# A change to a kernel

A Trainium2 kernel in raw Bass. Each change is traced through the code before it is run; then its result is given, and at the end why.

## The inputs

The reference program's inputs, by name, type and shape:

~~~text
x: float32 [4, 128, 128]
ctx_1024: float32 [4, 2048, 128]
mask_BxSxS2_bk1: bool [4, 128, 2048]
L0_xattn_Wq: float32 [128, 128]
L0_xattn_bq: float32 [128]
L0_xattn_Wk: float32 [128, 128]
L0_xattn_bk: float32 [128]
L0_xattn_Wv: float32 [128, 128]
L0_xattn_bv: float32 [128]
L0_xattn_Wo: float32 [128, 128]
L0_xattn_bo: float32 [128]
L0_attn_rms_w: float32 [128]
L0_attn_in_proj_w: float32 [128, 800]
L0_attn_in_proj_b: float32 [800]
L0_attn_conv_w: float32 [256, 4]
L0_attn_conv_b: float32 [256]
L0_attn_gate_w: float32 [256, 112]
L0_attn_gate_b: float32 [112]
L0_attn_log_dt_scale: float32 [16]
L0_attn_Q_w: float32 [256, 256]
L0_attn_readout_w: float32 [32, 256]
L0_attn_out_w: float32 [256, 128]
L0_attn_gn_w: float32 [256]
L0_attn_gn_b: float32 [256]
L0_attn_D_param: float32 [256]
L0_ffn_kernel: float32 [128, 128]
L0_ffn_bias: float32 [128]
L0_ffn_a: float32 [128, 16]
L0_ffn_b: float32 [16, 128]
~~~

## The kernel

This version passes the check below. Parts that the changes do not touch are left out, as marked.

~~~python
from contextlib import ExitStack
import concourse.bass as bass
from concourse import mybir
ALU = mybir.AluOpType
ACT = mybir.ActivationFunctionType
F32 = mybir.dt.float32
BF16 = mybir.dt.bfloat16
U8 = mybir.dt.uint8
U16 = mybir.dt.uint16
I32 = mybir.dt.int32
AX = mybir.AxisListType
P = 128
NB = 4
S = 128
DM = 128
NK = 2048
H = 16
DH = DM // H
BLK = 512
KT = BLK // P
TOK = NB * S
DI = 256
HD = DI // H
C = 4
NC = S // C
NPAIR = C * (C - 1) // 2
BIG = 1.0e30
SCALE = float(DH) ** -0.5
EPS_LN = 1e-5
EPS_RMS = 1e-6
GN = 16
LN2 = 0.6931471805599453
ONES_PAIR = 1.0 + 0x3F80 / 2.0 ** 23
NBLK = NK // BLK
UNITS = 2 * KT
ALL_MASKED = NB * (NK - BLK) // 2 * 0x0101
K_LEVEL = [0, 1, 2, 0, 1, 0]
Q_LEVEL = [0, 0, 0, 1, 1, 2]
NTERM = len(K_LEVEL)
MROW = NTERM * DH
VEC = {n: i for i, n in enumerate(
    ["bq", "bk", "rms", "xg_b0", "xg_b1", "k_b0", "k_b1", "z_b0", "z_b1", "v_b"]
    + [f"cw{i}{j}" for i in range(2) for j in range(4)]
    + ["cb0", "cb1", "gn_w0", "gn_w1", "gn_b0", "gn_b1", "d0", "d1", "gate_b", "log_dt", "freq", "sgn",
       "eps_ln", "eps_both", "root_shift", "norm_floor", "norm_eps", "one"])}
NVEC = len(VEC)
def perceiver_kernel(nc, x, ctx_t, mask, wq, wk, wv, wo, vec, rows, ident, avg, heads, w_in, w_gate, w_q, w_read,
                     w_out, ffn_w, ffn_at, ffn_b, out):
    ctx = ExitStack()
    with ctx:
        def sb(name, shape, dt=F32):
            return ctx.enter_context(nc.sbuf_tensor(name, shape, dt))
        def pb(name, shape, dt=F32):
            return ctx.enter_context(nc.psum_tensor(name, shape, dt))
        def sem(name):
            return ctx.enter_context(nc.semaphore(name))
        scratch = nc.dram_tensor("scratch", [2 * DI + 2 * H + 9 * H, TOK], F32, kind="Internal").ap()
        ROW_K, ROW_Q, ROW_V, ROW_G = 0, DI, 2 * DI, 2 * DI + 2 * H
        ROW_N = ROW_G + 7 * H
# ... lines 60 to 70 left out
        heads_sb = sb("heads_sb", [P, 2, H])
# ... lines 72 to 83 left out
        mv = sb("mv", [P, NB, 2])
        lnv = sb("lnv", [P, NB])
        rstd = sb("rstd", [P, NB])
        xn = sb("xn", [P, NB, DM])
        xn_t = sb("xn_t", [P, TOK])
        xb = sb("xb", [P, NB, DM])
        q_f = sb("q_f", [P, TOK])
# ... lines 91 to 112 left out
        def chain_view(stack, half):
            flat = stack[:, :, :].rearrange("p h k -> p (h k)").bitcast(F32)
            return flat[:, 2048 * half:2048 * (half + 1)]
# ... lines 116 to 123 left out
        SLOT = C + 1
        NS = (NC + 1) * SLOT
# ... lines 126 to 128 left out
        def carve(n):
            at[0] += n
            return flat2[:, at[0] - n:at[0]]
# ... lines 132 to 139 left out
        squares = chain_view(k_stack[3], 0).rearrange("p (i t) -> p i t", i=4)
# ... lines 141 to 145 left out
        rq2 = sb("rq2", [P, NB])
# ... lines 147 to 163 left out
        knorm_rows = k_r[0:H, :]
        qnorm_rows = q_split[:, :, :].rearrange("p l t -> p (l t)").bitcast(F32)[0:H, 0:TOK]
        g_rows = q_r[0:7 * H, :]
        v_own, v_swap = v_flat[:, 0:S], v_flat[:, S:2 * S]
        sig_bc, sig_br = pair(v_flat, 1), pair(v_flat, 2)
# ... lines 169 to 175 left out
        T = dict(zip(names, room))
        ab, ee, uu, lnu, corr, sp = (pair(v_flat, 3 + i) for i in range(6))
# ... lines 178 to 185 left out
        gdm = sb("gdm", [P, 8])
        gdv = sb("gdv", [P, 8])
        gln = sb("gln", [P, 8])
        grs = sb("grs", [P, 8])
        gsc = sb("gsc", [P, 8])
        gbi = sb("gbi", [P, 8])
        yn = sigc
# ... lines 193 to 212 left out
        SA = [pb(f"SA{i}", [P, BLK]) for i in range(2)]
        SB = [pb(f"SB{i}", [P, 2, BLK]) for i in range(2)]
        MI = pb("MI", [P, BLK])
        OT = pb("OT", [P, BLK])
# ... lines 217 to 222 left out
        dve_early = sem("dve_early")
# ... lines 224 to 230 left out
        ln_var = sem("ln_var")
# ... lines 232 to 263 left out
        act_done = sem("act_done")
# ... lines 265 to 269 left out
        kp_copied = sem("kp_copied")
        vp_done = sem("vp_done")
        vp_copied = sem("vp_copied")
# ... lines 273 to 295 left out
        c1_done = sem("c1_done")
# ... lines 297 to 301 left out
        gv_done = sem("gv_done")
        grs_done = sem("grs_done")
# ... lines 304 to 319 left out
        mm_g = sem("mm_g")
# ... lines 321 to 332 left out
        g_maskset = sem("g_maskset")
        g_q = sem("g_q")
        bank_set = sem("bank_set")
        norm_copied = sem("norm_copied")
        norm_stored = sem("norm_stored")
        norm_loaded = sem("norm_loaded")
        squared = sem("squared")
        pool_done = sem("pool_done")
        phasors_done = sem("phasors_done")
        prefix_done = sem("prefix_done")
        fades_done = sem("fades_done")
        rq_done = sem("rq_done")
        rk_done = sem("rk_done")
        turn_done = sem("turn_done")
        chunks_done = sem("chunks_done")
        pool_retrieved = sem("pool_retrieved")
        norms_summed = sem("norms_summed")
# ... lines 350 to 355 left out
        def col(name, n=P):
            return vec_sb[0:n, VEC[name]:VEC[name] + 1]
# ... lines 358 to 361 left out
        DVE_CHUNKS = 4
        POOL_CHUNKS = [(0, 8), (8, 8), (16, 8), (24, NC - DVE_CHUNKS - 24)]
# ... lines 364 to 381 left out
        def _(sp):
# ... lines 383 to 435 left out
            for s in range(2):
                sp.dma_start(v_own[64 * s:64 * (s + 1), :], v_src[s]).then_inc(v_loaded, 16)
                sp.dma_start(v_swap[64 * s:64 * (s + 1), :], v_src[1 - s]).then_inc(v_loaded, 16)
            sp.wait_ge(gate_copied, 1)
            sp.dma_start(scratch[ROW_G:ROW_G + 7 * H, :], g_rows).then_inc(g_stored, 16)
            sp.wait_ge(g_stored, 16)
            for s in range(2):
                sp.dma_start(g_ch[64 * s:64 * (s + 1), :, :],
                             scratch[ROW_G:ROW_G + 7 * H, :].rearrange("(h g) (b t) -> b h g t", g=7, b=NB))\
                    .then_inc(g_loaded, 16)
            for rows_of, row, copied, store, load, dst in (
                    (knorm_rows, ROW_N, norm_copied, norm_stored, norm_loaded, T["nk"]),
                    (qnorm_rows, ROW_N + H, norm_copied, norm_stored, norm_loaded, T["nq"])):
                nth = 1 if dst is T["nk"] else 2
                sp.wait_ge(copied, nth)
                sp.dma_start(scratch[row:row + H, :], rows_of).then_inc(store, 16)
                sp.wait_ge(store, 16 * nth)
                for s in range(2):
                    sp.dma_start(dst[64 * s:64 * (s + 1), :],
                                 scratch[row:row + H, :].rearrange("h (b t) -> b h t", b=NB)).then_inc(load, 16)
            sp.wait_ge(qp_copied, 2)
            sp.dma_start(scratch[ROW_Q:ROW_Q + DI, :].rearrange("(i p) t -> p i t", i=2), kq_rows[:, 2:4, :])\
                .then_inc(q_stored, 16)
            sp.wait_ge(q_stored, 16)
            for s in range(2):
                sp.dma_start(q_ch[64 * s:64 * (s + 1), :],
                             scratch[ROW_Q:ROW_Q + DI, :].rearrange("(h d) (b t) -> b h d t", d=HD, b=NB))\
                    .then_inc(q_loaded, 16)
            sp.wait_ge(res_done, 1)
            sp.dma_start(out.rearrange("b s d -> s b d"), res[:, :, :]).then_inc(stored, 16)
            sp.wait_ge(stored, 16)
        @block.gpsimd
        def _(pool):
# ... lines 469 to 490 left out
            G = nc.gpsimd
# ... lines 492 to 508 left out
            def run(ins):
                pool_n[0] += 1
                ins.then_inc(pool_done, 1)
            def settle():
                pool.wait_ge(pool_done, pool_n[0])
            def twist(re, im, dst, src, by, p0, p1):
                run(G.tensor_tensor(p0, src, by[0], ALU.mult))
                run(G.tensor_tensor(p1, src, by[1], ALU.mult))
                settle()
                run(G.tensor_tensor(re(dst), re(p0), im(p1), ALU.subtract))
                run(G.tensor_tensor(im(dst), im(p0), re(p1), ALU.add))
# ... lines 520 to 523 left out
            for r, off in enumerate((1, 2)):
                X, Y = inside[r % 2], inside[1 - r % 2]
# ... lines 526 to 535 left out
            while off < NC:
                X, Y = tot[r % 2], tot[1 - r % 2]
# ... lines 538 to 553 left out
                G.tensor_tensor(bank_c[:, 0:HD, 0:NC, 1 + j], kc[:, :, :, j],
                                fade_to_end.rearrange("p c o -> p o c").to_broadcast([P, HD, NC]), ALU.mult)\
                    .then_inc(bank_set, 1)
            pool.wait_ge(rq_done, 1)
            run(G.tensor_tensor(T["gq"][:, :], T["rq"][:, :], sig_bc[:, 1, :], ALU.mult))
            settle()
            G.tensor_tensor(T["t5"][:, :], T["gq"][:, :], ph[1][:, 0, :], ALU.mult).then_inc(turn_done, 1)
            G.tensor_tensor(T["t6"][:, :], T["gq"][:, :], ph[1][:, 1, :], ALU.mult).then_inc(turn_done, 1)
# ... lines 562 to 570 left out
        def _(act):
# ... lines 572 to 579 left out
            def k_evac(b):
                act.wait_ge(k_done, b + 1)
                src = SB[b // 2][:, b % 2, :]
                nc.scalar.activation(k_f[:, b, :], src, ACT.Identity, bias=col("bk")).then_inc(k_copied, 1)
                nc.scalar.activation(k_split[:, b, 0, :], src, ACT.Identity, bias=col("bk")).then_inc(k_copied, 1)
# ... lines 585 to 600 left out
            def v_evac(b):
                act.wait_ge(v_done, b + 1)
                nc.scalar.activation(v_ones[:, b, :, :, 0:DH],
                                     SB[b // 2][:, b % 2, :].rearrange("p (t h d) -> p t h d", t=KT, h=H), ACT.Copy)\
                    .then_inc(v_copied, 1)
# ... lines 606 to 608 left out
            def m_evac(b):
                act.wait_ge(mT_done, b + 1)
                nc.scalar.activation(m_t[:, b, :], MI[0:3 * H, 0:S // 2].bitcast(BF16), ACT.Copy).then_inc(mT_copied, 1)
            def m_stack(b):
                act.wait_ge(mT_copied, b + 1)
                act.dma_start(q_stack[MROW:MROW + 3, :, S * b:S * (b + 1)], m_t[:, b, :]).then_inc(m_stacked, 16)
# ... lines 615 to 664 left out
            def root_recip(dst, tmp, src, eps, ready, value, done, scale=1.0):
                act.wait_ge(ready, value)
                n = act_n[0] = act_n[0] + 1
                nc.scalar.activation(tmp, src, ACT.Ln, bias=eps, scale=scale).then_inc(act_done, 1)
                act.wait_ge(act_done, n)
                nc.scalar.activation(dst, tmp, ACT.Exp, scale=-0.5).then_inc(done, 1)
# ... lines 671 to 683 left out
            act.wait_ge(vp_done, 1)
            nc.scalar.activation(v_rows, SA[0][0:2 * H, :], ACT.Identity, bias=col("v_b", 2 * H)).then_inc(vp_copied, 1)
            for i in range(2):
                act.wait_ge(conv_done, i + 1)
                nc.scalar.activation(sigc[:, i, :], conv[:, i, :], ACT.Sigmoid).then_inc(sigc_done, 1)
            for i in range(2):
                act.wait_ge(z_done, i + 1)
                nc.scalar.activation(sigz[:, i, :], (SA[1], OT)[i][:, :], ACT.Sigmoid, bias=col(f"z_b{i}"))\
                    .then_inc(sigz_done, 1)
            act.wait_ge(gate_done, 1)
            nc.scalar.activation(g_rows, MI[0:7 * H, :], ACT.Identity, bias=col("gate_b", 7 * H)).then_inc(gate_copied, 1)
            for i in range(2):
                act.wait_ge(qp_done, i + 1)
                nc.scalar.activation(kq_rows[:, 2 + i, :], SB[0][:, i, :], ACT.Copy).then_inc(qp_copied, 1)
            for i, src in enumerate((SB[1][0:H, 0, :], SA[0][0:H, :])):
                act.wait_ge(norms_summed, i + 1)
                nc.scalar.activation((knorm_rows, qnorm_rows)[i], src, ACT.Copy).then_inc(norm_copied, 1)
            act.wait_ge(g_loaded, 32)
            nc.scalar.activation(sig_om[:, :], g_ch[:, 1, :], ACT.Sigmoid, scale=2.0).then_inc(sig_g, 1)
            nc.scalar.activation(sig_bc[:, :, :], g_ch[:, 2:4, :], ACT.Sigmoid).then_inc(sig_g, 1)
            nc.scalar.activation(sig_br[:, :, :], g_ch[:, 5:7, :], ACT.Sigmoid).then_inc(sig_g, 1)
            act.preload_act_table_set("natural_log_exp_and_others")
            nc.scalar.activation(ab[:, :, :], g_ch[:, 0:5:4, :], ACT.Abs).then_inc(abs_done, 1)
            act.wait_ge(abs_done, 1)
            nc.scalar.activation(ee[:, :, :], ab[:, :, :], ACT.Exp, scale=-1.0).then_inc(exp_g, 1)
            nc.scalar.activation(elds[:, :], col("log_dt"), ACT.Exp).then_inc(exp_g, 1)
            act.wait_ge(u_done, 1)
            nc.scalar.activation(lnu[:, :, :], uu[:, :, :], ACT.Ln).then_inc(ln_g, 1)
            def norm_recip(dst, tmp, src):
                nc.scalar.activation(tmp, src, ACT.Ln, scale=2.0 ** 30, bias=col("norm_floor")).then_inc(act_done, 1)
                for func, kw in ((ACT.Exp, dict(scale=0.5, bias=col("root_shift"))), (ACT.Ln, dict(bias=col("norm_eps")))):
                    act_n[0] += 1
                    act.wait_ge(act_done, act_n[0])
                    nc.scalar.activation(tmp, tmp, func, **kw).then_inc(act_done, 1)
                act_n[0] += 1
                act.wait_ge(act_done, act_n[0])
                return nc.scalar.activation(dst, tmp, ACT.Exp, scale=-1.0)
            act.wait_ge(ratio_done, 1)
            nc.scalar.activation(T["lr"][:, :], T["ratio"][:, :], ACT.Ln).then_inc(ln_g, 1)
            act.wait_ge(nsq_done, 1)
            n = act_n[0] = act_n[0] + 1
            nc.scalar.activation(T["lnsq"][:, :], T["nsq"][:, :], ACT.Ln).then_inc(act_done, 1)
            act.wait_ge(act_done, n)
            nc.scalar.activation(T["yy"][:, :], T["lnsq"][:, :], ACT.Exp, scale=-0.5).then_inc(mm_g, 1)
            act.wait_ge(ell_done, 1)
            nc.scalar.activation(T["mm"][:, :], T["ell"][:, :], ACT.Exp).then_inc(mm_g, 1)
            nc.scalar.activation(T["m2"][:, :], T["ell"][:, :], ACT.Exp, scale=2.0).then_inc(mm_g, 1)
            act.wait_ge(norm_loaded, 64)
            norm_recip(T["rk"][:, :], T["lnk"][:, :], T["nk"][:, :]).then_inc(rk_done, 1)
            act.wait_ge(c1_done, 1)
            n = act_n[0] = act_n[0] + 1
            nc.scalar.activation(T["l1"][:, :], T["c1"][:, :], ACT.Ln).then_inc(act_done, 1)
            act.wait_ge(act_done, n)
            nc.scalar.activation(T["rt"][:, :], T["l1"][:, :], ACT.Exp, scale=0.5).then_inc(mm_g, 1)
            act.wait_ge(norm_loaded, 64)
            norm_recip(T["rq"][:, :], T["lnq"][:, :], T["nq"][:, :]).then_inc(rq_done, 1)
            root_recip(grs[:, :], gln[:, :], MI[:, 8:16], col("eps_ln"), gv_done, 1, grs_done)
            for i in range(2):
                act.wait_ge(gbi_done, i + 1)
                for b in range(NB):
                    j = NB * i + b
                    nc.scalar.activation(yn[:, i, S * b:S * (b + 1)], SB[0][:, i, S * b:S * (b + 1)], ACT.Identity,
                                         scale=gsc[:, j:j + 1], bias=gbi[:, j:j + 1]).then_inc(yn_done, 1)
            root_recip(rstd[:, :], lnv[:, :], mv[:, :, 1], col("eps_ln"), ln_var, 3, ln_rstd)
            act.wait_ge(xnT_done, 3)
            nc.scalar.activation(xn_t[:, :], MI[:, :], ACT.Copy).then_inc(xnT_copied, 1)
        @block.vector
        def _(dve):
            count = [0]
            dve_done = dve_early
            def step(ins):
                count[0] += 1
                ins.then_inc(dve_done, 1)
            def link(ins):
                step(ins)
                dve.wait_ge(dve_done, count[0])
            nc.vector.memset(OT[:, :], 0.0).then_inc(ot_zeroed, 1)
            k0_filler = k_stack[0][:, :, :].rearrange("p h k -> p (h k)").bitcast(F32)
            nc.vector.memset(k0_filler[:, 0:1024], ONES_PAIR).then_inc(kst0_filled, 1)
            dve.wait_ge(s_x, 16)
            for b in range(NB):
                step(nc.vector.bn_stats(stats[:, b, :], x_sb[:, b, :]))
            dve.wait_ge(dve_done, count[0])
            for b in range(NB):
                last = nc.vector.bn_aggr(mv[:, b, :], stats[:, b, :])
                if b < NB - 1:
                    step(last)
            last.then_inc(ln_var, 1)
            dve.wait_ge(dve_done, count[0])
            nc.vector.memset(k0_filler[:, 1024:2048], ONES_PAIR).then_inc(kst0_filled, 1)
            dve.wait_ge(ln_rstd, 1)
            for b in range(NB):
                nc.vector.tensor_scalar(xn[:, b, :], x_sb[:, b, :], mv[:, b, 0:1], rstd[:, b:b + 1],
                                        ALU.subtract, ALU.mult).then_inc(xn_ready, 1)
            nc.vector.memset(k0_filler[:, 2048:4096], ONES_PAIR).then_inc(kst0_filled, 1)
            def k_levels(b):
                dve.wait_ge(k_copied, 2 * b + 2)
                link(nc.vector.tensor_tensor(k_r[:, :], k_f[:, b, :], k_split[:, b, 0, :], ALU.subtract))
                link(nc.vector.tensor_copy(k_split[:, b, 1, :], k_r[:, :]))
                nc.vector.tensor_tensor(k_split[:, b, 2, :], k_r[:, :], k_split[:, b, 1, :], ALU.subtract)\
                    .then_inc(k_split_done, 1)
                dve.wait_ge(k_split_done, b + 1)
# ... lines 786 to 795 left out
            def head_max(n):
                b, h = divmod(n, H)
                dve.wait_ge(score_done, n + 1)
                if h == 0:
                    dve.wait_ge(mask_ready, b + 1)
                if n >= 2:
                    dve.wait_ge(max_done, n - 1)
                nc.vector.tensor_tensor_reduce(junk[:, n % 2, :], SA[n % 2][:, :], mask_neg[:, b, :], 1.0, -3.0e38,
                                               ALU.add, ALU.max, mx[:, b, h:h + 1]).then_inc(max_done, 1)
            def negate_max(b):
                dve.wait_ge(max_done, H * (b + 1))
                link(nc.vector.tensor_scalar(mflag[:, :], mx[:, b, :], -0.5 * BIG, 2.0 * BIG, ALU.is_lt, ALU.mult))
                link(nc.vector.scalar_tensor_tensor(mneg[:, :], mx[:, b, :], -1.0, mflag[:, :], ALU.mult, ALU.subtract))
                link(nc.vector.tensor_copy(m_split[:, b, 0:H], mneg[:, :]))
                link(nc.vector.tensor_tensor(mrest[:, :], mneg[:, :], m_split[:, b, 0:H], ALU.subtract))
                link(nc.vector.tensor_copy(m_split[:, b, H:2 * H], mrest[:, :]))
                nc.vector.tensor_tensor(m_split[:, b, 2 * H:3 * H], mrest[:, :], m_split[:, b, H:2 * H], ALU.subtract)\
                    .then_inc(mneg_done, 1)
                dve.wait_ge(mneg_done, b + 1)
            def normalise(b):
                dve.wait_ge(oT_done, b + 1)
                o_v = MI[:, :].rearrange("p (h e) -> p h e", h=H)
                link(nc.vector.reciprocal(rden[:, :].rearrange("p (h e) -> p h e", e=1), o_v[:, :, DH:DH + 1]))
                link(nc.vector.tensor_tensor(attn[:, b % 2, :].rearrange("p (h d) -> p h d", h=H), o_v[:, :, 0:DH],
                                             rden[:, :].rearrange("p (h e) -> p h e", e=1).to_broadcast([P, H, DH]),
                                             ALU.mult))
                nc.vector.tensor_tensor(attn[:, b % 2, :], attn[:, b % 2, :], rows_sb[:, 0, :], ALU.add).then_inc(attn_done, 1)
            def residual(b):
                dve.wait_ge(wo_done, b + 1)
                dve.wait_ge(xb_done, NB)
                nc.vector.tensor_tensor(x1[:, b, :], MI[:, 0:DM], xb[:, b, :], ALU.add).then_inc(x1_done, 1)
# ... lines 827 to 840 left out
            V = nc.vector
# ... lines 842 to 937 left out
            def need(n):
                dve.wait_ge(dve_done, n)
            def run(ins):
                step(ins)
                return count[0]
            def moments(nth):
                for b in range(NB):
                    a = run(V.bn_stats(stats[:, b, :], x_src[:, b, :]))
                need(a)
                for b in range(NB):
                    a = V.bn_aggr(mv[:, b, :], stats[:, b, :])
                    if b < NB - 1:
                        step(a)
                a.then_inc(ln_var, 1)
                dve.wait_ge(ln_var, nth)
            dve.wait_ge(x1_done, NB)
            x_src = x1
            moments(2)
            dve.wait_ge(rms_done, 1)
            for b in range(NB):
                V.tensor_scalar(xr[:, b, :], x1[:, b, :], mv[:, b, 0:1], rq2[:, b:b + 1], ALU.subtract, ALU.mult)\
                    .then_inc(xn_ready, 1)
            dve.wait_ge(ln_rstd, 2)
            for b in range(NB):
                V.tensor_scalar(hn[:, b, :], x1[:, b, :], mv[:, b, 0:1], rstd[:, b:b + 1], ALU.subtract, ALU.mult)\
                    .then_inc(h2_done, 1)
            dve.wait_ge(s_late, 176)
# ... lines 965 to 991 left out
            def tt(o, x0, x1_, op):
                return run(V.tensor_tensor(o, x0, x1_, op))
# ... lines 994 to 1003 left out
            for g, products in enumerate((g0, g1)):
                run(V.tensor_reduce(gv[:, g, :, :].rearrange("p c j -> p (c j)"),
                                    products.rearrange("p d c j -> p (c j) d"), AX.X, ALU.add))
            dve.wait_ge(exp_g, 2)
            V.tensor_scalar(uu[:, :, :], ee[:, :, :], 1.0, None, ALU.add).then_inc(u_done, 1)
            dve.wait_ge(u_done, 1)
            a = run(V.scalar_tensor_tensor(corr[:, :, :], uu[:, :, :], -1.0, ee[:, :, :], ALU.add, ALU.subtract))
# ... lines 1011 to 1035 left out
            b_ = run(V.scalar_tensor_tensor(t("t2"), t("w2"), 4.0, t("n1s"), ALU.mult, ALU.add))
# ... lines 1037 to 1042 left out
            need(b_)
            V.tensor_tensor(t("nsq"), t("t2"), t("flag"), ALU.add).then_inc(nsq_done, 1)
            a = tt(t("t4"), t("n1"), t("flag"), ALU.add)
            dve.wait_ge(ln_g, 2)
            V.scalar_tensor_tensor(t("ell"), t("lr"), 4.0, sig_br[:, 1, :], ALU.mult, ALU.mult).then_inc(ell_done, 1)
            dve.wait_ge(mm_g, 1)
            dve.wait_ge(nsq_done, 1)
            a = tt(t("t5"), t("yy"), t("yy"), ALU.mult)
            need(a)
            a = tt(t("t6"), t("t5"), t("nsq"), ALU.mult)
            need(a)
            a = run(V.tensor_scalar(t("t7"), t("t6"), -0.5, 1.5, ALU.mult, ALU.add))
# ... lines 1055 to 1064 left out
            need(a)
            V.tensor_scalar(t("c1"), t("t1"), 0.0, 1.0e-6, ALU.max, ALU.add).then_inc(c1_done, 1)
            need(b_)
            V.tensor_tensor(m_three, m_pair[:, :, 0:2], mc[:, :, 2:4], ALU.mult).then_inc(fades_done, 1)
            V.tensor_tensor(coef_c[:, :, 0:1], m_pair[:, :, 0:1], m_pair[:, :, 2:3], ALU.mult).then_inc(fades_done, 1)
            dve.wait_ge(rk_done, 1)
            a = tt(t("brk"), sig_br[:, 0, :], t("rk"), ALU.mult)
            need(a)
            a = run(V.scalar_tensor_tensor(t("t3"), t("brk"), -1.0, t("mm"), ALU.mult, ALU.mult))
# ... lines 1074 to 1107 left out
            cosp, sinp = ph[1][:, 0, :], ph[1][:, 1, :]
            dve.wait_ge(v_loaded, 64)
            dve.wait_ge(mm_g, 4)
            a = tt(t("vp"), sig_bc[:, 0, :], t("rt"), ALU.mult)
            need(a)
            tt(t("t4"), t("brk"), t("vp"), ALU.mult)
            dve.wait_ge(prefix_done, 1)
# ... lines 1115 to 1162 left out
            a = run(V.tensor_tensor(gdm[:, :], gdm[:, :], gdm[:, :], ALU.mult))
            need(a)
            V.tensor_tensor(gdv[:, :], gdm[:, :], gmv[:, :, 1], ALU.add).then_inc(gdv_done, 1)
            dve.wait_ge(grs_done, 1)
            for i in range(2):
                a = run(V.tensor_scalar(gsc[:, NB * i:NB * (i + 1)], grs[:, NB * i:NB * (i + 1)], col(f"gn_w{i}"), None, ALU.mult))
            need(a)
            a = run(V.tensor_tensor(gdm[:, :], gmean[:, :], gsc[:, :], ALU.mult))
# ... lines 1171 to 1186 left out
            moments(3)
            a = run(V.tensor_tensor(res[:, :, :], x2[:, :, :],
                                    rows_sb[:, 2:3, :].to_broadcast([P, NB, DM]), ALU.add))
            dve.wait_ge(ln_rstd, 3)
            need(count[0])
            for b in range(NB):
                V.tensor_scalar(xn[:, b, :], x2[:, b, :], mv[:, b, 0:1], rstd[:, b:b + 1], ALU.subtract, ALU.mult)\
                    .then_inc(xn_ready, 1)
# ... lines 1195 to 1198 left out
        def _(pe):
            def k_project(b):
                pe.wait_ge(s_ctx[min(b, 1)], 16)
                nc.tensor.matmul(SB[b // 2][:, b % 2, :], wk_sb[:, :], ctx_sb[:, b, :], start=True, stop=True)\
                    .then_inc(k_done, 1)
            def v_project(b, dst):
                for t in range(KT):
                    last = nc.tensor.matmul(dst[:, P * t:P * (t + 1)], ctx_sb[:, b, P * t:P * (t + 1)], wv_sb[:, :],
                                            start=True, stop=True)
                last.then_inc(v_done, 1)
# ... lines 1209 to 1225 left out
            def score(n):
                b, h = divmod(n, H)
                if h == 0:
                    pe.wait_ge(k_stacked[b], 16 * NTERM)
                if n == 0:
                    pe.wait_ge(q_stacked, 16 * (NTERM // 2))
                    pe.wait_ge(q_stacked_lo, 16 * (NTERM // 2))
                if n >= 2:
                    pe.wait_ge(max_done, n - 1)
                nc.tensor.matmul(SA[n % 2][:, :], q_stack[:, h, S * b:S * (b + 1)], k_stack[b][:, h, :],
                                 start=True, stop=True).then_inc(score_done, 1)
            def turn_max(b):
                pe.wait_ge(mneg_done, b + 1)
                if b >= 2:
                    pe.wait_ge(x1_done, b - 1)
                if b == 0:
                    pe.wait_ge(xnT_copied, 1)
                nc.tensor.transpose(MI[0:3 * H, 0:S // 2].bitcast(BF16), m_split[:, b, :], id_bf[:, :]).then_inc(mT_done, 1)
# ... lines 1244 to 1291 left out
            def turn_out(b):
                pe.wait_ge(o_copied, b + 1)
                if b >= 1:
                    pe.wait_ge(x1_done, b)
                pe.wait_ge(mT_copied, b + 1)
                for g in range(4):
                    last = nc.tensor.transpose(MI[:, S * g:S * (g + 1)], o_sb[:, b % 2, S * g:S * (g + 1)], id_sb[:, :])
                last.then_inc(oT_done, 1)
            def turn_attn(b):
                pe.wait_ge(attn_done, b + 1)
                nc.tensor.transpose(MI[:, 0:S], attn[:, b % 2, :], id_sb[:, :]).then_inc(aT_done, 1)
            def project_out(b):
                pe.wait_ge(aT_copied, b + 1)
                pe.wait_ge(s_wo, 16)
                nc.tensor.matmul(MI[:, 0:DM], attn_t[:, b % 2, :], wo_sb[:, :], start=True, stop=True).then_inc(wo_done, 1)
            MM = nc.tensor.matmul
# ... lines 1308 to 1331 left out
                def values(u):
                    t, half = divmod(u, 2)
                    pe.wait_ge(unit_exp, n * UNITS + u + 1)
                    for i in range(8):
                        g, j = divmod(8 * half + i, 4)
                        last = MM(OT[32 * j:32 * j + DH + 1, S * g:S * (g + 1)], v_ones[:, 0, t, 8 * half + i, :],
                                  probs[:, u % 2, i, :], start=(t == 0 and g == 0), stop=(t == KT - 1),
                                  skip_group_check=True)
                    last.then_inc(unit_pv, 1)
# ... lines 1341 to 1402 left out
            for i in range(2):
                MM(SB[0][:, i, :], w_in_sb[:, DI + P * i:DI + P * (i + 1)], xr_t[:, :], start=True, stop=True).then_inc(xg_done, 1)
            for i in range(2):
                MM(SB[1][:, i, :], w_in_sb[:, 2 * DI + P * i:2 * DI + P * (i + 1)], xr_t[:, :], start=True, stop=True)\
                    .then_inc(kp_done, 1)
            MM(SA[0][0:2 * H, :], w_in_sb[:, 3 * DI:3 * DI + 2 * H], xr_t[:, :], start=True, stop=True).then_inc(vp_done, 1)
            MM(SA[1][:, :], w_in_sb[:, 0:P], xr_t[:, :], start=True, stop=True).then_inc(z_done, 1)
            MM(OT[:, :], w_in_sb[:, P:2 * P], xr_t[:, :], start=True, stop=True).then_inc(z_done, 1)
            for i in range(2):
                pe.wait_ge(xc_done, i + 1)
                last = MM(MI[0:7 * H, :], w_gate_sb[:, i, :], xc[:, i, :], start=(i == 0), stop=(i == 1))
            last.then_inc(gate_done, 1)
            pe.wait_ge(xg_copied, 2)
            for o in range(2):
                for i in range(2):
                    last = MM(SB[0][:, o, :], w_q_sb[:, i, P * o:P * (o + 1)], xc[:, i, :], start=(i == 0), stop=(i == 1))
                last.then_inc(qp_done, 1)
            for g in range(2):
                for i in range(2):
                    pe.wait_ge(squared, 2 * g + i + 1)
                    pe.wait_ge(kp_copied, 2)
                    pe.wait_ge(vp_copied, 1)
                    last = MM((SB[1][0:H, 0, :], SA[0][0:H, :])[g], heads_sb[:, i, :], squares[:, 2 * g + i, :], start=(i == 0),
                              stop=(i == 1))
                last.then_inc(norms_summed, 1)
            MM(SB[1][:, 1, 0:DM], fat_sb[:, :], fb_sb[:, :], start=True, stop=True).then_inc(ab_mm_done, 1)
            pe.wait_ge(parts_done, 2)
            pe.wait_ge(wrs_done, 1)
# ... lines 1431 to 1455 left out
INPUTS = ["x", "ctx_t", "mask", "wq", "wk", "wv", "wo", "vec", "rows", "ident", "avg", "heads", "w_in", "w_gate", "w_q",
          "w_read", "w_out", "ffn_w", "ffn_at", "ffn_b"]
def kernel(**inputs):
# ... lines 1459 to 1464 left out
    def put(name, v):
        cols[name][:v.shape[0], 0] = v
# ... lines 1467 to 1483 left out
    put("log_dt", np.tile(a["L0_attn_log_dt_scale"], 8))
    put("freq", np.tile((f32(1.0) / f32(10000.0) ** (np.arange(H, dtype=f32) / f32(H))).astype(f32), 8))
    put("sgn", np.repeat(np.array([-1.0, 1.0], f32), 64))
    put("eps_ln", np.full(P, EPS_LN, f32))
    put("eps_both", np.full(P, EPS_LN * EPS_RMS, f32))
    put("norm_floor", np.full(P, 1.0e-28 * 2.0 ** 30, f32))
    put("norm_eps", np.full(P, 1.0e-6, f32))
    put("one", np.ones(P, f32))
    put("root_shift", np.full(P, -15 * LN2, f32))
# ... lines 1493 to 1519 left out
    aps = [nc.dram_tensor(f"in_{k}", v.shape, mybir.dt.from_np(v.dtype), kind="ExternalInput").ap()
           for k, v in arrays.items()]
    out = nc.dram_tensor("out", (NB, S, DM), F32, kind="ExternalOutput").ap()
# ... lines 1523 to 1526 left out
~~~

## The check

Each version is built for the chip and then run in the instruction-level simulator with its race detector on. The run must end, and the outputs must be finite and agree with the reference within bounds. A version can fail by a data race, a semaphore race, a deadlock, NaN or inf, wrong values, a read of memory that it has not written, or a refusal by the build. The simulator fills memory that was never written with NaN and refuses most reads of bytes that still belong to an earlier tile. The race detector takes semaphore waits and drains, with what follows from them, as order. Queue order serves between TensorE's matmuls and transposes, except in the row-tile case below; on another engine it does not order a compute instruction's write after an earlier compute instruction's read, whatever the distance. It also counts as data races, when nothing orders them, two engines on one PSUM bank and 32-partition quadrant, reads included; two matmuls from different row tiles of one tiling mode into one bank and quadrant; and two Pool instructions in which different Q7 cores both read or both write the same 16 partitions, the cores being counted from each operand's start partition. A wait on an engine's compute instruction covers its earlier compute instructions. Most reads of SBUF or PSUM bytes last written under another tensor's name are refused, padding included.

## Change 1, to the kernel above

~~~diff
--- before.py
+++ after.py
@@ -42,7 +42,7 @@
     ["bq", "bk", "rms", "xg_b0", "xg_b1", "k_b0", "k_b1", "z_b0", "z_b1", "v_b"]
     + [f"cw{i}{j}" for i in range(2) for j in range(4)]
     + ["cb0", "cb1", "gn_w0", "gn_w1", "gn_b0", "gn_b1", "d0", "d1", "gate_b", "log_dt", "freq", "sgn",
-       "eps_ln", "eps_both", "root_shift", "norm_floor", "norm_eps", "one"])}
+       "eps_ln", "eps_both", "root_shift", "root_back", "norm_floor", "norm_eps", "one"])}
 NVEC = len(VEC)
 def perceiver_kernel(nc, x, ctx_t, mask, wq, wk, wv, wo, vec, rows, ident, avg, heads, w_in, w_gate, w_q, w_read,
                      w_out, ffn_w, ffn_at, ffn_b, out):
@@ -84,6 +84,10 @@
         mv = sb("mv", [P, NB, 2])
         lnv = sb("lnv", [P, NB])
         rstd = sb("rstd", [P, NB])
+        var_eps = sb("var_eps", [P, NB])
+        var_both = sb("var_both", [P, NB])
+        newton = sb("newton", [P, NB])
+        newton8 = sb("newton8", [P, 8])
         xn = sb("xn", [P, NB, DM])
         xn_t = sb("xn_t", [P, TOK])
         xb = sb("xb", [P, NB, DM])
@@ -186,6 +190,7 @@
         gdm = sb("gdm", [P, 8])
         gdv = sb("gdv", [P, 8])
         gln = sb("gln", [P, 8])
+        gln2 = sb("gln2", [P, 8])
         grs = sb("grs", [P, 8])
         gsc = sb("gsc", [P, 8])
         gbi = sb("gbi", [P, 8])
@@ -333,6 +338,9 @@
         g_maskset = sem("g_maskset")
         g_q = sem("g_q")
         bank_set = sem("bank_set")
+        knorm_loaded = sem("knorm_loaded")
+        kroot_done = sem("kroot_done")
+        qnorm_done = sem("qnorm_done")
         norm_copied = sem("norm_copied")
         norm_stored = sem("norm_stored")
         norm_loaded = sem("norm_loaded")
@@ -342,7 +350,6 @@
         prefix_done = sem("prefix_done")
         fades_done = sem("fades_done")
         rq_done = sem("rq_done")
-        rk_done = sem("rk_done")
         turn_done = sem("turn_done")
         chunks_done = sem("chunks_done")
         pool_retrieved = sem("pool_retrieved")
@@ -436,6 +443,12 @@
             for s in range(2):
                 sp.dma_start(v_own[64 * s:64 * (s + 1), :], v_src[s]).then_inc(v_loaded, 16)
                 sp.dma_start(v_swap[64 * s:64 * (s + 1), :], v_src[1 - s]).then_inc(v_loaded, 16)
+            sp.wait_ge(norm_copied, 1)
+            sp.dma_start(scratch[ROW_N:ROW_N + H, :], knorm_rows).then_inc(norm_stored, 16)
+            sp.wait_ge(norm_stored, 16)
+            for s in range(2):
+                sp.dma_start(T["nk"][64 * s:64 * (s + 1), :],
+                             scratch[ROW_N:ROW_N + H, :].rearrange("h (b t) -> b h t", b=NB)).then_inc(knorm_loaded, 16)
             sp.wait_ge(gate_copied, 1)
             sp.dma_start(scratch[ROW_G:ROW_G + 7 * H, :], g_rows).then_inc(g_stored, 16)
             sp.wait_ge(g_stored, 16)
@@ -443,16 +456,6 @@
                 sp.dma_start(g_ch[64 * s:64 * (s + 1), :, :],
                              scratch[ROW_G:ROW_G + 7 * H, :].rearrange("(h g) (b t) -> b h g t", g=7, b=NB))\
                     .then_inc(g_loaded, 16)
-            for rows_of, row, copied, store, load, dst in (
-                    (knorm_rows, ROW_N, norm_copied, norm_stored, norm_loaded, T["nk"]),
-                    (qnorm_rows, ROW_N + H, norm_copied, norm_stored, norm_loaded, T["nq"])):
-                nth = 1 if dst is T["nk"] else 2
-                sp.wait_ge(copied, nth)
-                sp.dma_start(scratch[row:row + H, :], rows_of).then_inc(store, 16)
-                sp.wait_ge(store, 16 * nth)
-                for s in range(2):
-                    sp.dma_start(dst[64 * s:64 * (s + 1), :],
-                                 scratch[row:row + H, :].rearrange("h (b t) -> b h t", b=NB)).then_inc(load, 16)
             sp.wait_ge(qp_copied, 2)
             sp.dma_start(scratch[ROW_Q:ROW_Q + DI, :].rearrange("(i p) t -> p i t", i=2), kq_rows[:, 2:4, :])\
                 .then_inc(q_stored, 16)
@@ -461,6 +464,12 @@
                 sp.dma_start(q_ch[64 * s:64 * (s + 1), :],
                              scratch[ROW_Q:ROW_Q + DI, :].rearrange("(h d) (b t) -> b h d t", d=HD, b=NB))\
                     .then_inc(q_loaded, 16)
+            sp.wait_ge(norm_copied, 2)
+            sp.dma_start(scratch[ROW_N + H:ROW_N + 2 * H, :], qnorm_rows).then_inc(norm_stored, 16)
+            sp.wait_ge(norm_stored, 32)
+            for s in range(2):
+                sp.dma_start(T["nq"][64 * s:64 * (s + 1), :],
+                             scratch[ROW_N + H:ROW_N + 2 * H, :].rearrange("h (b t) -> b h t", b=NB)).then_inc(norm_loaded, 16)
             sp.wait_ge(res_done, 1)
             sp.dma_start(out.rearrange("b s d -> s b d"), res[:, :, :]).then_inc(stored, 16)
             sp.wait_ge(stored, 16)
@@ -554,7 +563,22 @@
                 G.tensor_tensor(bank_c[:, 0:HD, 0:NC, 1 + j], kc[:, :, :, j],
                                 fade_to_end.rearrange("p c o -> p o c").to_broadcast([P, HD, NC]), ALU.mult)\
                     .then_inc(bank_set, 1)
+            def product(dst, x0, x1_):
+                run(G.tensor_tensor(T[dst][:, :], T[x0][:, :], T[x1_][:, :], ALU.mult))
+                settle()
             pool.wait_ge(rq_done, 1)
+            product("t7", "nq", "nrq")
+            product("t7", "t7", "nrq")
+            run(G.tensor_scalar(T["t7"][:, :], T["t7"][:, :], -0.5, 1.5, ALU.mult, ALU.add))
+            settle()
+            product("nrq", "nrq", "t7")
+            product("r2", "nq", "nrq")
+            G.tensor_scalar(T["r2"][:, :], T["r2"][:, :], 1.0e-6, 0.0, ALU.add, ALU.add).then_inc(qnorm_done, 1)
+            pool.wait_ge(rq_done, 2)
+            product("t7", "rq", "r2")
+            run(G.tensor_scalar(T["t7"][:, :], T["t7"][:, :], -1.0, 2.0, ALU.mult, ALU.add))
+            settle()
+            product("rq", "rq", "t7")
             run(G.tensor_tensor(T["gq"][:, :], T["rq"][:, :], sig_bc[:, 1, :], ALU.mult))
             settle()
             G.tensor_tensor(T["t5"][:, :], T["gq"][:, :], ph[1][:, 0, :], ALU.mult).then_inc(turn_done, 1)
@@ -690,14 +714,24 @@
                 act.wait_ge(z_done, i + 1)
                 nc.scalar.activation(sigz[:, i, :], (SA[1], OT)[i][:, :], ACT.Sigmoid, bias=col(f"z_b{i}"))\
                     .then_inc(sigz_done, 1)
+            def root_of_norm(y, tmp, src):
+                nc.scalar.activation(tmp, src, ACT.Ln, scale=2.0 ** 30, bias=col("norm_floor")).then_inc(act_done, 1)
+                act_n[0] += 1
+                act.wait_ge(act_done, act_n[0])
+                return nc.scalar.activation(y, tmp, ACT.Exp, scale=-0.5, bias=col("root_back"))
+            act.wait_ge(norms_summed, 1)
+            nc.scalar.activation(knorm_rows, SB[1][0:H, 0, :], ACT.Copy).then_inc(norm_copied, 1)
             act.wait_ge(gate_done, 1)
             nc.scalar.activation(g_rows, MI[0:7 * H, :], ACT.Identity, bias=col("gate_b", 7 * H)).then_inc(gate_copied, 1)
             for i in range(2):
                 act.wait_ge(qp_done, i + 1)
                 nc.scalar.activation(kq_rows[:, 2 + i, :], SB[0][:, i, :], ACT.Copy).then_inc(qp_copied, 1)
-            for i, src in enumerate((SB[1][0:H, 0, :], SA[0][0:H, :])):
-                act.wait_ge(norms_summed, i + 1)
-                nc.scalar.activation((knorm_rows, qnorm_rows)[i], src, ACT.Copy).then_inc(norm_copied, 1)
+            act.preload_act_table_set("natural_log_exp_and_others")
+            act.wait_ge(knorm_loaded, 32)
+            root_of_norm(T["nrm"][:, :], T["lnk"][:, :], T["nk"][:, :]).then_inc(kroot_done, 1)
+            act.preload_act_table_set("sigmoid_and_others")
+            act.wait_ge(norms_summed, 2)
+            nc.scalar.activation(qnorm_rows, SA[0][0:H, :], ACT.Copy).then_inc(norm_copied, 1)
             act.wait_ge(g_loaded, 32)
             nc.scalar.activation(sig_om[:, :], g_ch[:, 1, :], ACT.Sigmoid, scale=2.0).then_inc(sig_g, 1)
             nc.scalar.activation(sig_bc[:, :, :], g_ch[:, 2:4, :], ACT.Sigmoid).then_inc(sig_g, 1)
@@ -707,36 +741,32 @@
             act.wait_ge(abs_done, 1)
             nc.scalar.activation(ee[:, :, :], ab[:, :, :], ACT.Exp, scale=-1.0).then_inc(exp_g, 1)
             nc.scalar.activation(elds[:, :], col("log_dt"), ACT.Exp).then_inc(exp_g, 1)
+            act.preload_act_table_set("natural_log")
             act.wait_ge(u_done, 1)
             nc.scalar.activation(lnu[:, :, :], uu[:, :, :], ACT.Ln).then_inc(ln_g, 1)
-            def norm_recip(dst, tmp, src):
-                nc.scalar.activation(tmp, src, ACT.Ln, scale=2.0 ** 30, bias=col("norm_floor")).then_inc(act_done, 1)
-                for func, kw in ((ACT.Exp, dict(scale=0.5, bias=col("root_shift"))), (ACT.Ln, dict(bias=col("norm_eps")))):
-                    act_n[0] += 1
-                    act.wait_ge(act_done, act_n[0])
-                    nc.scalar.activation(tmp, tmp, func, **kw).then_inc(act_done, 1)
-                act_n[0] += 1
-                act.wait_ge(act_done, act_n[0])
-                return nc.scalar.activation(dst, tmp, ACT.Exp, scale=-1.0)
             act.wait_ge(ratio_done, 1)
             nc.scalar.activation(T["lr"][:, :], T["ratio"][:, :], ACT.Ln).then_inc(ln_g, 1)
             act.wait_ge(nsq_done, 1)
             n = act_n[0] = act_n[0] + 1
             nc.scalar.activation(T["lnsq"][:, :], T["nsq"][:, :], ACT.Ln).then_inc(act_done, 1)
-            act.wait_ge(act_done, n)
-            nc.scalar.activation(T["yy"][:, :], T["lnsq"][:, :], ACT.Exp, scale=-0.5).then_inc(mm_g, 1)
+            act.preload_act_table_set("natural_log_exp_and_others")
             act.wait_ge(ell_done, 1)
             nc.scalar.activation(T["mm"][:, :], T["ell"][:, :], ACT.Exp).then_inc(mm_g, 1)
             nc.scalar.activation(T["m2"][:, :], T["ell"][:, :], ACT.Exp, scale=2.0).then_inc(mm_g, 1)
-            act.wait_ge(norm_loaded, 64)
-            norm_recip(T["rk"][:, :], T["lnk"][:, :], T["nk"][:, :]).then_inc(rk_done, 1)
+            act.wait_ge(act_done, n)
+            nc.scalar.activation(T["yy"][:, :], T["lnsq"][:, :], ACT.Exp, scale=-0.5).then_inc(mm_g, 1)
             act.wait_ge(c1_done, 1)
             n = act_n[0] = act_n[0] + 1
             nc.scalar.activation(T["l1"][:, :], T["c1"][:, :], ACT.Ln).then_inc(act_done, 1)
             act.wait_ge(act_done, n)
-            nc.scalar.activation(T["rt"][:, :], T["l1"][:, :], ACT.Exp, scale=0.5).then_inc(mm_g, 1)
-            act.wait_ge(norm_loaded, 64)
-            norm_recip(T["rq"][:, :], T["lnq"][:, :], T["nq"][:, :]).then_inc(rq_done, 1)
+            nc.scalar.activation(T["rt"][:, :], T["l1"][:, :], ACT.Exp, scale=-0.5).then_inc(mm_g, 1)
+            act.wait_ge(norm_loaded, 32)
+            root_of_norm(T["nrq"][:, :], T["lnq"][:, :], T["nq"][:, :]).then_inc(rq_done, 1)
+            act.wait_ge(qnorm_done, 1)
+            n = act_n[0] = act_n[0] + 1
+            nc.scalar.activation(T["lnq"][:, :], T["r2"][:, :], ACT.Ln).then_inc(act_done, 1)
+            act.wait_ge(act_done, n)
+            nc.scalar.activation(T["rq"][:, :], T["lnq"][:, :], ACT.Exp, scale=-1.0).then_inc(rq_done, 1)
             root_recip(grs[:, :], gln[:, :], MI[:, 8:16], col("eps_ln"), gv_done, 1, grs_done)
             for i in range(2):
                 act.wait_ge(gbi_done, i + 1)
@@ -757,6 +787,11 @@
             def link(ins):
                 step(ins)
                 dve.wait_ge(dve_done, count[0])
+            def sharpen(y, x, tmp):
+                dve.wait_ge(dve_done, count[0])
+                link(nc.vector.tensor_tensor(tmp, x, y, ALU.mult))
+                link(nc.vector.scalar_tensor_tensor(tmp, tmp, -0.5, y, ALU.mult, ALU.mult))
+                link(nc.vector.scalar_tensor_tensor(y, tmp, 1.5, y, ALU.add, ALU.mult))
             nc.vector.memset(OT[:, :], 0.0).then_inc(ot_zeroed, 1)
             k0_filler = k_stack[0][:, :, :].rearrange("p h k -> p (h k)").bitcast(F32)
             nc.vector.memset(k0_filler[:, 0:1024], ONES_PAIR).then_inc(kst0_filled, 1)
@@ -771,7 +806,9 @@
             last.then_inc(ln_var, 1)
             dve.wait_ge(dve_done, count[0])
             nc.vector.memset(k0_filler[:, 1024:2048], ONES_PAIR).then_inc(kst0_filled, 1)
+            step(nc.vector.tensor_scalar(var_eps[:, :], mv[:, :, 1], EPS_LN, None, ALU.add))
             dve.wait_ge(ln_rstd, 1)
+            sharpen(rstd[:, :], var_eps[:, :], newton[:, :])
             for b in range(NB):
                 nc.vector.tensor_scalar(xn[:, b, :], x_sb[:, b, :], mv[:, b, 0:1], rstd[:, b:b + 1],
                                         ALU.subtract, ALU.mult).then_inc(xn_ready, 1)
@@ -953,11 +990,15 @@
             dve.wait_ge(x1_done, NB)
             x_src = x1
             moments(2)
+            run(V.tensor_scalar(var_both[:, :], mv[:, :, 1], 1.0 + EPS_RMS, EPS_LN * EPS_RMS, ALU.mult, ALU.add))
+            run(V.tensor_scalar(var_eps[:, :], mv[:, :, 1], EPS_LN, None, ALU.add))
             dve.wait_ge(rms_done, 1)
+            sharpen(rq2[:, :], var_both[:, :], newton[:, :])
             for b in range(NB):
                 V.tensor_scalar(xr[:, b, :], x1[:, b, :], mv[:, b, 0:1], rq2[:, b:b + 1], ALU.subtract, ALU.mult)\
                     .then_inc(xn_ready, 1)
             dve.wait_ge(ln_rstd, 2)
+            sharpen(rstd[:, :], var_eps[:, :], newton[:, :])
             for b in range(NB):
                 V.tensor_scalar(hn[:, b, :], x1[:, b, :], mv[:, b, 0:1], rstd[:, b:b + 1], ALU.subtract, ALU.mult)\
                     .then_inc(h2_done, 1)
@@ -1004,6 +1045,12 @@
             for g, products in enumerate((g0, g1)):
                 run(V.tensor_reduce(gv[:, g, :, :].rearrange("p c j -> p (c j)"),
                                     products.rearrange("p d c j -> p (c j) d"), AX.X, ALU.add))
+            dve.wait_ge(knorm_loaded, 32)
+            dve.wait_ge(kroot_done, 1)
+            sharpen(t("nrm"), t("nk"), t("t2"))
+            link(V.tensor_tensor(t("t2"), t("nk"), t("nrm"), ALU.mult))
+            link(V.tensor_scalar(t("t2"), t("t2"), 1.0e-6, None, ALU.add))
+            run(V.reciprocal(t("rk"), t("t2")))
             dve.wait_ge(exp_g, 2)
             V.tensor_scalar(uu[:, :, :], ee[:, :, :], 1.0, None, ALU.add).then_inc(u_done, 1)
             dve.wait_ge(u_done, 1)
@@ -1045,7 +1092,7 @@
             a = tt(t("t4"), t("n1"), t("flag"), ALU.add)
             dve.wait_ge(ln_g, 2)
             V.scalar_tensor_tensor(t("ell"), t("lr"), 4.0, sig_br[:, 1, :], ALU.mult, ALU.mult).then_inc(ell_done, 1)
-            dve.wait_ge(mm_g, 1)
+            dve.wait_ge(mm_g, 3)
             dve.wait_ge(nsq_done, 1)
             a = tt(t("t5"), t("yy"), t("yy"), ALU.mult)
             need(a)
@@ -1067,7 +1114,6 @@
             need(b_)
             V.tensor_tensor(m_three, m_pair[:, :, 0:2], mc[:, :, 2:4], ALU.mult).then_inc(fades_done, 1)
             V.tensor_tensor(coef_c[:, :, 0:1], m_pair[:, :, 0:1], m_pair[:, :, 2:3], ALU.mult).then_inc(fades_done, 1)
-            dve.wait_ge(rk_done, 1)
             a = tt(t("brk"), sig_br[:, 0, :], t("rk"), ALU.mult)
             need(a)
             a = run(V.scalar_tensor_tensor(t("t3"), t("brk"), -1.0, t("mm"), ALU.mult, ALU.mult))
@@ -1108,7 +1154,10 @@
             cosp, sinp = ph[1][:, 0, :], ph[1][:, 1, :]
             dve.wait_ge(v_loaded, 64)
             dve.wait_ge(mm_g, 4)
-            a = tt(t("vp"), sig_bc[:, 0, :], t("rt"), ALU.mult)
+            dve.wait_ge(c1_done, 1)
+            sharpen(t("rt"), t("c1"), t("t2"))
+            link(V.tensor_tensor(t("t2"), t("rt"), t("c1"), ALU.mult))
+            a = tt(t("vp"), sig_bc[:, 0, :], t("t2"), ALU.mult)
             need(a)
             tt(t("t4"), t("brk"), t("vp"), ALU.mult)
             dve.wait_ge(prefix_done, 1)
@@ -1163,7 +1212,10 @@
             a = run(V.tensor_tensor(gdm[:, :], gdm[:, :], gdm[:, :], ALU.mult))
             need(a)
             V.tensor_tensor(gdv[:, :], gdm[:, :], gmv[:, :, 1], ALU.add).then_inc(gdv_done, 1)
+            dve.wait_ge(gv_done, 1)
+            run(V.tensor_scalar(gln2[:, :], MI[:, 8:16], EPS_LN, None, ALU.add))
             dve.wait_ge(grs_done, 1)
+            sharpen(grs[:, :], gln2[:, :], newton8[:, :])
             for i in range(2):
                 a = run(V.tensor_scalar(gsc[:, NB * i:NB * (i + 1)], grs[:, NB * i:NB * (i + 1)], col(f"gn_w{i}"), None, ALU.mult))
             need(a)
@@ -1187,7 +1239,9 @@
             moments(3)
             a = run(V.tensor_tensor(res[:, :, :], x2[:, :, :],
                                     rows_sb[:, 2:3, :].to_broadcast([P, NB, DM]), ALU.add))
+            run(V.tensor_scalar(var_eps[:, :], mv[:, :, 1], EPS_LN, None, ALU.add))
             dve.wait_ge(ln_rstd, 3)
+            sharpen(rstd[:, :], var_eps[:, :], newton[:, :])
             need(count[0])
             for b in range(NB):
                 V.tensor_scalar(xn[:, b, :], x2[:, b, :], mv[:, b, 0:1], rstd[:, b:b + 1], ALU.subtract, ALU.mult)\
@@ -1409,6 +1463,11 @@
             MM(SA[1][:, :], w_in_sb[:, 0:P], xr_t[:, :], start=True, stop=True).then_inc(z_done, 1)
             MM(OT[:, :], w_in_sb[:, P:2 * P], xr_t[:, :], start=True, stop=True).then_inc(z_done, 1)
             for i in range(2):
+                pe.wait_ge(squared, 0 + i + 1)
+                pe.wait_ge(kp_copied, 2)
+                last = MM(SB[1][0:H, 0, :], heads_sb[:, i, :], squares[:, 0 + i, :], start=(i == 0), stop=(i == 1))
+            last.then_inc(norms_summed, 1)
+            for i in range(2):
                 pe.wait_ge(xc_done, i + 1)
                 last = MM(MI[0:7 * H, :], w_gate_sb[:, i, :], xc[:, i, :], start=(i == 0), stop=(i == 1))
             last.then_inc(gate_done, 1)
@@ -1417,14 +1476,11 @@
                 for i in range(2):
                     last = MM(SB[0][:, o, :], w_q_sb[:, i, P * o:P * (o + 1)], xc[:, i, :], start=(i == 0), stop=(i == 1))
                 last.then_inc(qp_done, 1)
-            for g in range(2):
-                for i in range(2):
-                    pe.wait_ge(squared, 2 * g + i + 1)
-                    pe.wait_ge(kp_copied, 2)
-                    pe.wait_ge(vp_copied, 1)
-                    last = MM((SB[1][0:H, 0, :], SA[0][0:H, :])[g], heads_sb[:, i, :], squares[:, 2 * g + i, :], start=(i == 0),
-                              stop=(i == 1))
-                last.then_inc(norms_summed, 1)
+            for i in range(2):
+                pe.wait_ge(squared, 2 + i + 1)
+                pe.wait_ge(vp_copied, 1)
+                last = MM(SA[0][0:H, :], heads_sb[:, i, :], squares[:, 2 + i, :], start=(i == 0), stop=(i == 1))
+            last.then_inc(norms_summed, 1)
             MM(SB[1][:, 1, 0:DM], fat_sb[:, :], fb_sb[:, :], start=True, stop=True).then_inc(ab_mm_done, 1)
             pe.wait_ge(parts_done, 2)
             pe.wait_ge(wrs_done, 1)
@@ -1486,6 +1542,7 @@
     put("sgn", np.repeat(np.array([-1.0, 1.0], f32), 64))
     put("eps_ln", np.full(P, EPS_LN, f32))
     put("eps_both", np.full(P, EPS_LN * EPS_RMS, f32))
+    put("root_back", np.full(P, 15 * LN2, f32))
     put("norm_floor", np.full(P, 1.0e-28 * 2.0 ** 30, f32))
     put("norm_eps", np.full(P, 1.0e-6, f32))
     put("one", np.ones(P, f32))
~~~

### Trace

1. Inventory, in diff order.
- `VEC` gains `root_back`; `put` fills it with 15·LN2.
- New SBUF: `var_eps`, `var_both`, `newton` ([P,4] fp32, 16 B each), and `newton8`, `gln2` (32 B each).
- Semaphores `knorm_loaded`, `kroot_done`, `qnorm_done` are added; `rk_done` goes.
- SP: the k-norm store and load move before the gate; the q-norm pair moves after the q load.
- Pool: a Newton chain on `nq`, `nrq`, `t7`, `r2`, `rq`.
- ACT: `root_of_norm` replaces `norm_recip`, the k-norm evacuation moves up, table preloads are added, `yy` moves after `mm`/`m2`, and `rt` becomes a reciprocal root.
- DVE: `sharpen` and its calls on `rstd`, `rq2`, `nrm`, `rt`, `grs`; new reads of `mv[:, :, 1]` and of `MI[:, 8:16]`.
- PE: the k-norm matmuls move ahead of the gate matmuls, the q-norm ones stay late.

2. Space and names. Growth is 112 B per partition, small. `T["nrm"]`, `T["nrq"]` and `T["r2"]` come from `names` in left-out lines, as does their aliasing, so nothing is claimed about them.

3. SP order. SP waits `norm_copied` 1 before `gate_copied`. Could that form a cycle? ACT issues the k-norm copy after the z copies, waiting `norms_summed` 1. PE raises it after `squared` 2 and `kp_copied` 2, ahead of its gate matmuls, and ACT raises `kp_copied` before `vp_done`'s copy as far as printed. No printed line makes k squares depend on the gate; the producer of `squared` is left out. ACT then waits `knorm_loaded` 32, met by two DMAs of 16 that SP issues before its gate wait. ACT waits `norms_summed` 2 afterwards, which needs nothing from SP's later lines. `norm_loaded` now gets 2·16 = 32, matching ACT's wait. `norm_stored` goes 16, then 32. No cycle in the printed lines.

4. `mm_g`. Old order was yy, mm, m2, rt; the new one is mm 1, m2 2, yy 3, rt 4. DVE now waits 3 before `yy`. ACT's `mm` needs `ell_done`, and DVE issues `ell` before that wait. On DVE `c1` follows the wait for `mm_g` 3, which counts `yy`, and `rt` needs `c1_done`. It progresses.

5. Arithmetic. `sharpen`: tmp = x·y, tmp = −0.5·x·y², y = (tmp+1.5)·y, a Newton step for x^−0.5. `root_of_norm` gives exp(−0.5·ln(2^30·x)+15·ln2) = x^−0.5, with the floor bounding it at 1e14 for x = 0, where x·y is 0. `rt` is now c1^−0.5 and `t2 = rt*c1` is the root that `vp` needs. `var_both` = var·(1+EPS_RMS)+EPS_LN·EPS_RMS is the expected expansion of the combined root. Values hold on the printed lines.

6. Pool chain. Each `product` ends in `settle`. The first read of `nq` follows `rq_done` 1, which ACT raises after `norm_loaded` 32. The write of `r2` raises `qnorm_done`, and ACT's `Ln` waits for it. ACT rewrites `lnq` only after `qnorm_done`, which followed `rq_done` 1, so its own earlier read is finished. Pool writes `t7`, which DVE also used: does DVE's read come first? ACT raises `rq_done` after waiting `c1_done`, and DVE's Newton use of `t7` precedes `c1` in its queue, so the printed use is covered. Later uses of `t7` are left out. All Pool operands are the SBUF tiles in `T`; none is PSUM.

7. `rk` on DVE. The reciprocal is a counted step, and later `need(b_)` waits for a higher count, so the `brk` read is ordered without `rk_done`. `sharpen` of `nrm` waits both `knorm_loaded` 32 and `kroot_done` 1.

8. First LayerNorm. The DVE loop does four counted `bn_stats`, giving count 4. The `bn_aggr` loop steps b = 0, 1, 2, giving count 7. The fourth runs `last.then_inc(ln_var, 1)` and does not touch `dve_done`. Then `dve.wait_ge(dve_done, count[0])` waits for 7, which covers aggregates 0 to 2 only. A `memset` of `k0_filler` follows, then the new `step(nc.vector.tensor_scalar(var_eps[:, :], mv[:, :, 1], EPS_LN, None, ALU.add))`. It reads `mv[:, 3, 1]`, written by the fourth `bn_aggr`. Does any wait between them cover that write? The `ln_var` value is awaited by ACT, and DVE learns of it only at `dve.wait_ge(ln_rstd, 1)`, one line below the new read. The Trainium skill's Vector engine page says the DRAIN does not make a same-engine read-after-write safe and a semaphore is needed; it reports one intervening op removes the stale read in measurement. The check, however, takes only waits and drains as order, and the `memset` is neither. So `mv[:, 3, 1]` is written and read unordered: a data race on every schedule.

9. The later sites differ. `moments` ends with `dve.wait_ge(ln_var, nth)`, so the reads of `mv` after `moments(2)` and `moments(3)` are ordered. `sharpen` starts by waiting the whole count, covering `var_eps` and `var_both`. The in-place write of `rstd` follows `ln_rstd`, so it follows ACT's write.

10. Group norm. DVE adds `dve.wait_ge(gv_done, 1)` and reads `MI[:, 8:16]` into `gln2`. ACT runs `root_recip(grs, gln, MI[:, 8:16], ..., gv_done, 1, grs_done)`, whose `Ln` reads the same `MI` bytes after the same `gv_done` 1. Is one read ordered after the other? DVE waits `grs_done` only after its read, and ACT waits on nothing raised by it. Two engines read one bank on all four quadrants with no order. The Trainium skill's PSUM page counts ScalarE read against VectorE read as a collision, and the check counts reads too. Second, independent race.

11. PE banks. The early k-norm matmul writes `SB[1]` bank 0 after `kp_copied` 2, when ACT has finished reading both banks; ACT reads it back after `norms_summed` 1. The q-norm matmul writes `SA[0]` after `vp_copied` 1. Both closed.

12. Weighing. The earliest fault is step 8, the unordered read of `mv[:, 3, 1]` near the kernel's start; step 10's ACT and DVE reads of bank `MI` come later and are equally unordered. No cycle or value error appeared in the printed lines, and unseen keys of `T` leave a small chance of a build refusal. The forecast is a data race.

Verdict before the run: it fails with a data race (chance of passing: 3 in 100).

### Result

The version failed with a data race.

~~~text
RaceCondition: Single-core race (core 0)
READ(mv) without proper synchronization with prior op WRITE(mv) which is DVE instruction #10, but this READ is only synchronized with DVE instructions through #9.
Prior Instruction I-765 : DVE BNStatsAggregate out=[dt.float32@mv_set+6:[[8, 128], [1, 2]]] in=[dt.float32@stats_set+18:[[24, 128], [1, 6]]]  update:S[ln_var]++1
Current Instruction I-768 : DVE TensorScalarPtr out=[dt.float32@var_eps_set:[[4, 128], [1, 4]]] in=[dt.float32@mv_set+1:[[8, 128], [2, 4]], 0.00001] op0=AluOpType.add reverse0=False op1=AluOpType.bypass reverse1=False apply_transpose=False is_tensor_scalar_addr=False is_scalar_tensor_tensor=False is_tensor_tensor_scan=False negate_second_output=False  update:S[dve_early]++1
~~~

## Trying a fix

Step 8 found this: I-768 reads mv for var_eps, synchronized only through DVE #9, while I-765, aggregate #10, raises ln_var instead of dve_early. A DVE wait on ln_var 1 is needed. Step 10's MI collision needs the gln2 read after grs_done.

~~~diff
--- before.py
+++ after.py
@@ -807,4 +807,5 @@
             dve.wait_ge(dve_done, count[0])
             nc.vector.memset(k0_filler[:, 1024:2048], ONES_PAIR).then_inc(kst0_filled, 1)
+            dve.wait_ge(ln_var, 1)
             step(nc.vector.tensor_scalar(var_eps[:, :], mv[:, :, 1], EPS_LN, None, ALU.add))
             dve.wait_ge(ln_rstd, 1)
@@ -1214,6 +1215,6 @@
             V.tensor_tensor(gdv[:, :], gdm[:, :], gmv[:, :, 1], ALU.add).then_inc(gdv_done, 1)
             dve.wait_ge(gv_done, 1)
+            dve.wait_ge(grs_done, 1)
             run(V.tensor_scalar(gln2[:, :], MI[:, 8:16], EPS_LN, None, ALU.add))
-            dve.wait_ge(grs_done, 1)
             sharpen(grs[:, :], gln2[:, :], newton8[:, :])
             for i in range(2):
~~~

The ln_var wait covers the fourth aggregate. grs_done follows ACT's Exp, which waits for its Ln, so the DVE read of MI comes after ACT's. No semaphore count changes, and neither wait depends on later DVE work. The main risk is a second fault hidden so far, in the early k-norm load or in the aliasing of the T tiles, whose layout is in left-out lines. Chance of passing: 73 in 100.

The patched version passed the check.

The pass confirms that no race, deadlock or wrong value was reported for the patched version in this simulator run; it was not run on a chip. The `ln_var` wait cures the reported fault. The second hunk places DVE's `MI` read after ACT's, giving up the overlap of that read with ACT's `Ln` and `Exp`. No run reported the `MI` race or tested either hunk alone, so that hunk is not proven necessary.

## Why change 1 failed

The deciding rule comes from the check: only waits and drains, with what follows from them, give order here, and a wait covers no instruction later than the one it counts. Before the change, DVE first read `mv` after `dve.wait_ge(ln_rstd, 1)`, which ACT raises, in left-out lines, only after waiting for `ln_var`.

On a chip this pair is likely harmless: the `memset` stands between, and the Trainium skill's Vector engine page reports that one intervening DVE op removed the stale read. That is a measurement, not a guarantee; not run here.

For `MI` the check counts reads by two engines of one bank and quadrant, when nothing orders them, as a race. Before the change the printed lines had no DVE read beside ACT's there. The page that step 10 names measures overlapping reads of this kind as collisions, so that one could harm a chip; not run.

The trace in hindsight. The forecast was right, and step 8 decided it. Recounted: 112 B for the five new tensors, `mm_g` 1 to 4, `norm_loaded` 32, the floor bound of 1e14. Step 2 gave 112 B as the whole growth and left out the column that `root_back` adds to `VEC`, and so to `vec_sb` (4 B more if that tile is fp32 and `NVEC` wide; its declaration is left out); this does not touch the verdict. Steps 2, 3 and 6 rested partly on left-out lines (`names`, the producers of `squared`, later uses of `t7`) and said so. The patched version keeps these orders and passes, which settles for the simulator the doubts about a cycle, the values and the `T` names. Step 10's race was never reported by a run; the first race stopped the failing run, and the only try mended both places at once, so the pass fits step 10 but does not prove it.

To carry over. When a new instruction reads a whole tile written by a loop whose last write signals a different semaphore, count which writes the preceding wait really covers. When a second engine gains a read of a PSUM bank in a quadrant that another engine accesses, look for waits or drains that order the two accesses, directly or through other instructions.
